# A change to a kernel

A Trainium2 kernel in Tile. Each change is traced through the code before it is run; then its result is given, and at the end why.

## The inputs

From the reference program:

~~~python
kernel_name = 'mk_flamingo_gated_d2_seqx_r4_4bfe82'
~~~

The reference program's inputs, by name, type and shape:

~~~text
x: float32 [4, 1024, 256]
ctx_1024: float32 [4, 77, 256]
mask_BxS2_bf0: bool [4, 77]
g_xattn: float32 [2]
g_ffn: float32 [2]
L0_xattn_Wq_c: float32 [256, 256]
L0_xattn_bq_c: float32 [256]
L0_xattn_Wk_s: float32 [256, 256]
L0_xattn_bk_s: float32 [256]
L0_xattn_Wv_s: float32 [256, 256]
L0_xattn_bv_s: float32 [256]
L0_xattn_Wq_s: float32 [256, 256]
L0_xattn_bq_s: float32 [256]
L0_xattn_Wk_c: float32 [256, 256]
L0_xattn_bk_c: float32 [256]
L0_xattn_Wv_c: float32 [256, 256]
L0_xattn_bv_c: float32 [256]
L0_xattn_Wg: float32 [256, 512]
L0_xattn_bg: float32 [256]
L0_ffn_Wr: float32 [256, 8]
L0_ffn_Wi: float32 [8, 256, 256]
L0_ffn_Wo: float32 [8, 256, 256]
L1_xattn_W: float32 [256, 256]
L1_xattn_b: float32 [256]
L1_ffn_w1_w: float32 [1024, 256]
L1_ffn_w1_s: float32 [1024]
L1_ffn_w2_w: float32 [1024, 256]
L1_ffn_w2_s: float32 [1024]
L1_ffn_h1_w: float32 [1024, 1024]
L1_ffn_h1_s: float32 [1024]
L1_ffn_h2_w: float32 [1024, 1024]
L1_ffn_h2_s: float32 [1024]
L1_ffn_w3_w: float32 [256, 1024]
L1_ffn_w3_s: float32 [256]
~~~

## The kernel

This version passes the check below. Parts that the changes do not touch are left out, as marked.

~~~python
from contextlib import ExitStack
import concourse.bass as bass
import concourse.tile as tile
from concourse import mybir
from concourse._compat import with_exitstack
from concourse.masks import make_identity
F32 = mybir.dt.float32
F32R = mybir.dt.float32r
I32 = mybir.dt.int32
U8 = mybir.dt.uint8
AF = mybir.ActivationFunctionType
ALU = mybir.AluOpType
AX = mybir.AxisListType
P = 128
NB, S, D = 4, 1024, 256
L = 77
NL = NB * L
E = 8
HID = 1024
DK = D // P
HK = HID // P
T4 = 4
TOK = T4 * P
NBLK = NB * S // TOK
PER_B = S // TOK
EPS = 1e-5
BIASES = ["L0_xattn_bk_s", "L0_xattn_bv_s", "L0_xattn_bq_s", "L0_xattn_bv_c", "L0_xattn_bq_c",
          "L0_xattn_bk_c", "L1_xattn_b"]
SCALES = ["L1_ffn_w1_s", "L1_ffn_w2_s", "L1_ffn_h1_s", "L1_ffn_h2_s"]
COL = {n: DK * i for i, n in enumerate(BIASES)}
COL |= {n: DK * len(BIASES) + HK * i for i, n in enumerate(SCALES)}
NCOL = DK * len(BIASES) + HK * len(SCALES)
# ... lines 33 to 41 stand in the diff
        for i, (lhsT, rhs) in enumerate(pairs):
            nc.tensor.matmul(o, lhsT=lhsT, rhs=rhs, start=i == 0, stop=i == len(pairs) - 1)
    def mm3(o, pairs):
        mm(o, [p for (lh, ll), (rh, rl) in pairs for p in ((lh, rh), (lh, rl), (ll, rh))])
    def parts(pool, shape, tag, name, bufs=None):
        kw = {} if bufs is None else {"bufs": bufs}
        return tuple(
            pool.tile(shape, F32R, tag=f"{tag}{s}", name=f"{name}{s}", **kw) for s in "hl"
        )
    def both(pair, f):
        return tuple(f(t) for t in pair)
    def over_free(v, n):
        return v.rearrange("(o d) -> o d", o=1).broadcast_to([n, v.shape[0]])
    def rows(t):
        return t.rearrange("(k p) o -> p k o", p=P)
    ident = const.tile([P, P], F32, name="ident")
    make_identity(nc, ident)
    vecs = const.tile([P, NCOL], F32, name="vecs")
# ... lines 60 to 72 stand in the diff
        )
        nc.vector.tensor_scalar(
            y.bitcast(I32), t.bitcast(I32), -1.0, float(0x5F3759DF), ALU.mult, ALU.add
        )
        for _ in range(3):
            nc.vector.tensor_tensor(t, y, y, ALU.mult)
# ... lines 79 to 119 stand in the diff
        nc.vector.tensor_reduce(mx, scores, AX.X, ALU.max)
        nc.vector.tensor_tensor(
            s, scores, mx.unsqueeze(2).to_broadcast([P, T4, L]), ALU.subtract
        )
        nc.scalar.activation(s, s, AF.Exp, scale=scale)
        sm = pool.tile([P, T4], F32, tag="sum", name=f"sum_{name}")
        nc.vector.tensor_reduce(sm, s, AX.X, ALU.add)
        rc = pool.tile([P, T4], F32, tag="rc", name=f"rc_{name}")
        nc.vector.reciprocal(rc, sm)
        nc.vector.tensor_tensor(s, s, rc.unsqueeze(2).to_broadcast([P, T4, L]), ALU.mult)
        return s
    def attention(pool, xT, kT, b, add, scale, name):
        sp = ps(f"sp_{name}")
        mm3(sp[:L, :], [
            (both(kT, lambda t: t[:, k, b * L : (b + 1) * L]), both(xT, lambda t: t[:, k, :]))
            for k in range(DK)
        ])
        sT = pool.tile([L, TOK], F32, tag="sT", name=f"sT_{name}")
        nc.scalar.activation(sT, sp[:L, :], AF.Identity, bias=add)
        sc = ps(f"sc_{name}")[:, : T4 * L].rearrange("p (t l) -> p t l", l=L)
        for t in range(T4):
            nc.tensor.transpose(sc[:, t, :], sT[:, t * P : (t + 1) * P], ident[:L, :L])
        return softmax(pool, sc, scale, name)
    def transposed(pool, att, name):
        pt = ps(f"pat_{name}")
        for t in range(T4):
            nc.tensor.transpose(pt[:L, t * P : (t + 1) * P], att[:, t, :], ident)
        aT = parts(pool, [L, TOK], "aT", f"aT_{name}")
        nc.scalar.copy(aT[0], pt[:L, :])
        nc.vector.tensor_tensor(aT[1], pt[:L, :], aT[0], ALU.subtract)
        return aT
    def load(pool, name, shape, src, eng=None, dt=F32):
# ... lines 152 to 173 stand in the diff
    wkT = square("Wk_sT")
    wq_c = square("Wq_c")
    load_x(0)
    load_x(1)
    wqT = square("Wq_sT")
    wk_c = square("Wk_c")
    wvT = square("Wv_sT")
    wgT = load(ca, "wgT", [P, 2 * DK, D], rows(a["WgT"]))
    wvcT = square("Wv_cT", ca)
    bvs_bc = load(cs, "bvs_bc", [L, D], over_free(a["L0_xattn_bv_s"], L))
    bvc_bc = load(ca, "bvc_bc", [L, D], over_free(a["L0_xattn_bv_c"], L))
    bg_bc = load(ca, "bg_bc", [L, D], over_free(a["L0_xattn_bg"], L))
    gates = const.tile([P, 4], F32, name="gates")
    nc.sync.dma_start(out=gates[:, 0:2], in_=over_free(a["g_xattn"], P))
    nc.sync.dma_start(out=gates[:, 2:4], in_=over_free(a["g_ffn"], P))
    interp = load(ca, "interp", [L, S], a["interp"], nc.gpsimd, F32R)
    for i in range(2, 4):
        load_x(i)
    w1x_raw = load(cs, "w1x_raw", [P, DK, D], rows(a["L1_xattn_WT"]))
    wr_raw = load(cs, "wr_raw", [P, DK, E], rows(a["L0_ffn_Wr"]))
# ... lines 194 to 207 stand in the diff
            pp = ps(f"p_{name}_{j}")[:, :NL]
            mm(pp, [(w[:, k, j * P : (j + 1) * P], src[:, k, :]) for k in range(DK)])
            if bias is None:
                nc.scalar.copy(o[:, j, :], pp)
            elif relu:
                nc.vector.tensor_scalar(o[:, j, :], pp, col(bias, j), 0.0, ALU.add, ALU.max)
            else:
                nc.vector.tensor_scalar(o[:, j, :], pp, col(bias, j), None, ALU.add)
        return o
    kT = context_proj(cs, wkT, ctxT, "kT", "L0_xattn_bk_s")
    aT0 = split(ca, context_proj(cs, wq_c, kT, "aT0"), "aT0s")
    qT = context_proj(cs, wqT, ctxT, "qT", "L0_xattn_bq_s")
    bT0 = split(ca, context_proj(cs, wk_c, qT, "bT0"), "bT0s")
    vT = context_proj(cs, wvT, ctxT, "vT", "L0_xattn_bv_s")
    cb = ca.tile([L, 2 * NB], F32, name="cb")
    pcb = ps("pcb")
    for b in range(NB):
        sl = slice(b * L, (b + 1) * L)
        mm(pcb[:L, b : b + 1],
           [(kT[:, k, sl], col("L0_xattn_bq_c", k)) for k in range(DK)])
        mm(pcb[:L, NB + b : NB + b + 1],
           [(qT[:, k, sl], col("L0_xattn_bk_c", k)) for k in range(DK)])
    nc.scalar.copy(cb, pcb[:L, : 2 * NB])
    vg = parts(ca, [L, NB, 2 * D], "vg", "vg")
    for b in range(NB):
        sl = slice(b * L, (b + 1) * L)
        pv = ps(f"pv_{b}")
        mm(pv[:L, :D], [(ctxT[:, k, sl], wvT[:, k, :]) for k in range(DK)])
        tmp = cs.tile([L, 2 * D], F32, tag="tmp", name=f"v_{b}")
        nc.vector.tensor_tensor(tmp[:, :D], pv[:L, :D], bvs_bc, ALU.add)
        nc.vector.tensor_scalar(tmp[:, :D], tmp[:, :D], gh[:L], None, ALU.mult)
        pg = ps(f"pg1_{b}")
        mm(pg[:L, :D], [(vT[:, k, sl], wgT[:, k, :]) for k in range(DK)])
# ... lines 241 to 273 stand in the diff
                (both(bT0, lambda t: t[:, k, b * L : (b + 1) * L]),
                 both(xnT, lambda t: t[:, k, :])) for k in range(DK)
            ])
            nc.vector.tensor_reduce(m2[:, j : j + 1], p2[:L, :], AX.X, ALU.max)
            p2s.append(p2)
            xns.append(xn)
        dq = cb[:, NB + b : NB + b + 1]
        n2 = wa.tile([L, 1], F32, tag="n2", name=f"n2_{b}")
        nc.vector.tensor_reduce(n2, m2, AX.X, ALU.max)
        nc.vector.tensor_tensor(n2, n2, dq, ALU.add)
        nc.vector.tensor_tensor(n2, dq, n2, ALU.subtract)
        nc.vector.tensor_scalar(n2, n2, SC0, None, ALU.mult)
        t2 = wa.tile([L, PER_B], F32, tag="t2", name=f"t2_{b}")
        s2 = wa.tile([L, S], F32, tag="s2", name=f"s2_{b}", bufs=1)
        for j in range(PER_B):
            nc.scalar.activation(
                s2[:, j * TOK : (j + 1) * TOK], p2s[j][:L, :], AF.Exp, bias=n2, scale=SC0,
                accum_out=t2[:, j : j + 1],
            )
        r2 = wa.tile([L, 1], F32, tag="r2", name=f"r2_{b}")
        nc.vector.tensor_reduce(r2, t2, AX.X, ALU.add)
        nc.vector.reciprocal(r2, r2)
        state["a", b] = xns, atts, s2, r2
    def a_back(b):
        xns, atts, s2, r2 = state.pop(("a", b))
        nt = PER_B * T4
        s2T = wa.tile([P, nt, L], F32, tag="s2T", name=f"s2T_{b}", bufs=1)
        for j in range(PER_B):
            pt = ps(f"ps2T_{b}_{j}")[:, : T4 * L].rearrange("p (t l) -> p t l", l=L)
            for t in range(T4):
                c = (j * T4 + t) * P
                nc.tensor.transpose(pt[:, t, :], s2[:, c : c + P], ident[:L, :L])
            nc.scalar.copy(s2T[:, j * T4 : (j + 1) * T4, :], pt)
        def turned(src, name):
            pt = ps(f"p_{name}")
            for k in range(DK):
                nc.tensor.transpose(
                    pt[:, k * L : (k + 1) * L], src[:, k * P : (k + 1) * P], ident[:L, :L]
                )
            o = wa.tile([P, DK, L], F32, tag="turned", name=name)
            nc.scalar.copy(o, pt[:, : DK * L].rearrange("p (k l) -> p k l", l=L))
            return o
        pu = ps(f"pu_{b}")
        mm(pu[:L, :D], [(s2T[:, t, :], xns[t // T4][t % T4]) for t in range(nt)])
        u = wa.tile([L, D], F32, tag="u", name=f"u_{b}", bufs=1)
        nc.vector.tensor_scalar(u, pu[:L, :D], r2, None, ALU.mult)
        uT = turned(u, f"uT_{b}")
        pr = ps(f"pr_{b}")
# ... lines 322 to 338 stand in the diff
                pa = ps(f"pa_{i}_{t}")
                tc_ = slice(t * P, (t + 1) * P)
                if t % 2 == 0:
                    pb = ps(f"pb_{i}_{t}")
                sub = pb[:, (t % 2) * D : (t % 2 + 1) * D]
                mm(sub, [(interp[:, c], s[:, :D]) for s in ngs])
                mm(pa, [(aT[0][:, tc_], vg[0][:, b, :]), (aT[0][:, tc_], vg[1][:, b, :]),
                        (aT[1][:, tc_], vg[0][:, b, :])] + [(interp[:, c], s) for s in ngs])
                g = wa.tile([P, D], F32, tag="gate", name=f"gate_{i}_{t}")
# ... lines 348 to 390 stand in the diff
            return eq
        lg, mx = new("lg"), new("lm", 1)
        nc.vector.tensor_reduce(mx, pl, AX.X, ALU.max)
        nc.vector.tensor_tensor(lg, pl, wide(mx), ALU.subtract)
        one = first_of(lg, "f1")
        rest = new("rest")
        nc.vector.scalar_tensor_tensor(rest, one, -3.0e38, lg, ALU.mult, ALU.add)
        two = first_of(rest, "f2")
        w, sm, rc = new("w"), new("ws", 1), new("wr", 1)
        nc.scalar.activation(w, lg, AF.Exp)
        nc.vector.tensor_reduce(sm, w, AX.X, ALU.add)
        nc.vector.reciprocal(rc, sm)
# ... lines 403 to 456 stand in the diff
            )
    def low_bits():
        w = CH
        while w > 1:
            w //= 2
            nc.vector.tensor_tensor(
                bits[:, :w], bits[:, :w], bits[:, w : 2 * w], ALU.bitwise_or
            )
        nc.vector.tensor_scalar(bits[:, 0:1], bits[:, 0:1], 0xFFF, None, ALU.bitwise_and)
        f = const.tile([P, 2], F32, name="wider")
        nc.vector.tensor_copy(f[:, 0:1], bits[:, 0:1])
        nc.vector.tensor_scalar(f[:, 0:1], f[:, 0:1], 0.0, None, ALU.is_gt)
        nc.gpsimd.memset(f[:, 1:2], 1.0)
        pw = ps("pwider")
        mm(pw[:1, :1], [(f[:, 0:1], f[:, 1:2])])
# ... lines 472 to 487 stand in the diff
            return hi, lo
        h = []
        for o in range(HK):
            osl = slice(o * P, (o + 1) * P)
            p1, p2 = ps(f"p1_{i}_{o}"), ps(f"p2f_{i}_{o}")
            for p, n in ((p1, "w1"), (p2, "w2")):
                mm(p, [(fw[n][:, k, osl], v[:, k, :]) for k in range(DK) for v in xnT])
            s = wd.tile([P, TOK], F32, tag="act", name=f"silu_{i}_{o}")
            nc.scalar.activation(s, p1, AF.Silu, scale=col("L1_ffn_w1_s", o))
# ... lines 497 to 503 stand in the diff
                ph = ps(f"p{n}_{i}_{o}")
# ... lines 505 to 519 stand in the diff
            return w
        h = hp.tile([P, HK, TOK], F32, tag="h", name=f"h0_{i}")
        for o in range(HK):
            p1, p2 = ps(f"p1_{i}_{o}"), ps(f"p2f_{i}_{o}")
            for p, n in ((p1, "w1"), (p2, "w2")):
                w = stream(n, o)
                mm(p, [(w[:, k, :], xnT[:, k, :]) for k in range(DK)])
            s = wd.tile([P, TOK], F32, tag="act", name=f"silu_{i}_{o}")
            nc.scalar.activation(s, p1, AF.Silu, scale=col("L1_ffn_w1_s", o))
            nc.vector.scalar_tensor_tensor(
                h[:, o, :], p2, col("L1_ffn_w2_s", o), s, ALU.mult, ALU.mult
            )
        for n in ("h1", "h2"):
            g = hp.tile([P, HK, TOK], F32, tag="h", name=f"{n}_{i}")
            for o in range(HK):
                w = stream(n, o)
                ph = ps(f"p{n}_{i}_{o}")
                mm(ph, [(w[:, k, :], h[:, k, :]) for k in range(HK)])
                nc.scalar.activation(g[:, o, :], ph, AF.Gelu, scale=col(f"L1_ffn_{n}_s", o))
            h = g
        w3 = [stream("w3", o) for o in range(DK)]
        for t in range(0, T4, 2):
            po = ps(f"pdo_{i}_{t}").rearrange("p (t d) -> p t d", d=D)
            for f in range(2):
                c = slice((t + f) * P, (t + f + 1) * P)
# ... lines 545 to 596 stand in the diff
    pos = (np.arange(S, dtype=f) + f(0.5)) * f(L / S) - f(0.5)
    pos = np.clip(pos, f(0.0), f(L - 1))
    lo = np.floor(pos).astype(np.int32)
    hi = np.minimum(lo + 1, L - 1)
    w = (pos - lo.astype(f)).astype(f)
    m = np.zeros((L, S), f)
    np.add.at(m, (lo, np.arange(S)), f(1.0) - w)
    np.add.at(m, (hi, np.arange(S)), w)
    return m
def kernel(**inputs):
    import numpy as np
    import concourse.bacc as bacc
    from concourse.bass_utils import run_bass_kernel_spmd
    v = {k: np.asarray(i) for k, i in inputs.items()}
    def columns(name):
        return v[name].reshape(-1, P).T
    arrays = {
        "x": v["x"].reshape(NB * S, D),
        "ctx": v["ctx_1024"],
        "ctxT": v["ctx_1024"].reshape(NL, D).T,
        "mask": v["mask_BxS2_bf0"].reshape(NL),
        "maskT": v["mask_BxS2_bf0"].T,
        "g_xattn": v["g_xattn"],
        "g_ffn": v["g_ffn"],
        "vecs": np.concatenate([columns(n) for n in BIASES + SCALES], axis=1),
        "interp": _interp_matrix(),
        "Wk_sT": v["L0_xattn_Wk_s"].T,
# ... lines 624 to 632 left out
    for n in ("L0_xattn_bv_s", "L0_xattn_bv_c", "L0_xattn_bg", "L0_ffn_Wr", "L0_ffn_Wo",
              "L1_ffn_w3_s"):
# ... lines 635 to 639 left out
    for name, arr in arrays.items():
        arr = np.ascontiguousarray(arr)
        fed[f"in_{name}"] = arr
        aps[name] = nc.dram_tensor(
            f"in_{name}", arr.shape, mybir.dt.from_np(arr.dtype), kind="ExternalInput"
        ).ap()
    o = nc.dram_tensor("out_x", (NB * S, D), F32, kind="ExternalOutput").ap()
# ... lines 647 to 649 left out
    return r.results[0]["out_x"].reshape(NB, S, D)
~~~

## The check

Each version is built for the chip and then run in the instruction-level simulator with its race detector on. The run must end, and the outputs must be finite and agree with the reference within bounds. A version can fail by a data race, a semaphore race, a deadlock, NaN or inf, wrong values, a read of memory that it has not written, or a refusal by the build. The simulator fills memory that was never written with NaN and refuses most reads of bytes that still belong to an earlier tile. Tile gives a tile its slot at its first write; tiles of one tag take their slots in the order in which the code first writes them, while other ready work may be reordered; a deadlock over slots is found when the kernel is built.

## Change 1, to the kernel above

~~~diff
--- before.py
+++ after.py
@@ -33,9 +33,13 @@
 @with_exitstack
 def flamingo(ctx: ExitStack, tc: tile.TileContext, a: dict, out: bass.AP):
     nc = tc.nc
-    const = ctx.enter_context(tc.tile_pool(name="const", bufs=1))
-    small = ctx.enter_context(tc.tile_pool(name="small", bufs=4))
+    def opened(stack, name, bufs, side="right"):
+        return stack.enter_context(
+            tc.tile_pool(name=name, bufs=bufs, side=side, reuse_waits="tile")
+        )
+    const = opened(ctx, "const", 1, "left")
     psum = ctx.enter_context(tc.tile_pool(name="psum", bufs=8, space=bass.MemoryType.PSUM))
+    dram = ctx.enter_context(tc.tile_pool(name="dram", bufs=1, space=bass.MemoryType.DRAM))
     def ps(name):
         return psum.tile([P, 512], F32, tag="ps", name=name)
     def mm(o, pairs):
@@ -60,13 +64,11 @@
     nc.sync.dma_start(out=vecs, in_=a["vecs"])
     def col(name, i):
         return vecs[:, COL[name] + i : COL[name] + i + 1]
-    x = [const.tile([P, T4, D], F32, tag=f"x{i}", name=f"x{i}") for i in range(NBLK)]
-    def load_x(i):
-        nc.sync.dma_start(
-            out=x[i], in_=a["x"][i * TOK : (i + 1) * TOK].rearrange("(t p) d -> p t d", p=P)
-        )
-    def inverse_root(var, n, name):
-        v, t, y = (small.tile([P, n], F32, tag=tag, name=f"{tag}_{name}") for tag in ("v", "t", "y"))
+    def block(t, i):
+        return t[i * TOK : (i + 1) * TOK].rearrange("(t p) d -> p t d", p=P)
+    kept = dram.tile([NB * S, D], F32, name="kept")
+    def inverse_root(ln, var, n, name):
+        v, t, y = (ln.tile([P, n], F32, tag=tag, name=f"{tag}_{name}") for tag in ("v", "t", "y"))
         nc.vector.tensor_scalar(v, var, EPS, None, ALU.add)
         nc.vector.tensor_scalar(
             t.bitcast(I32), v.bitcast(I32), 1, None, ALU.logical_shift_right
@@ -79,41 +81,48 @@
             nc.vector.scalar_tensor_tensor(t, t, -0.5, v, ALU.mult, ALU.mult)
             nc.vector.scalar_tensor_tensor(y, t, 1.5, y, ALU.add, ALU.mult)
         return y
-    def layernorm(ln, i, what, whole=False, rows_of=None):
-        name = f"{what}_{i}"
-        st = small.tile([P, T4, 6], F32, tag="st", name=f"st_{name}")
-        mv = small.tile([P, T4, 2], F32, tag="mv", name=f"mv_{name}")
-        for t in range(T4):
-            nc.vector.bn_stats(out=st[:, t, :], in_=x[i][:, t, :])
-            nc.vector.bn_aggr(out=mv[:, t, :], in_=st[:, t, :])
-        rs = inverse_root(mv[:, :, 1], T4, name)
-        if rows_of:
-            xn = rows_of.tile([P, T4, D], F32, tag="xn", name=f"xn_{name}", bufs=4)
-            xn = [xn[:, t, :] for t in range(T4)]
-        else:
-            xn = [ln.tile([P, D], F32, tag="xn", name=f"xn_{name}_{t}", bufs=2) for t in range(T4)]
-        for t in range(T4):
-            nc.vector.tensor_scalar(
-                xn[t], x[i][:, t, :], mv[:, t, 0:1], rs[:, t : t + 1],
-                ALU.subtract, ALU.mult,
-            )
-        if whole:
-            xnT = ln.tile([P, DK, TOK], F32, tag="xnTh", name=f"xnT_{name}")
-        else:
-            xnT = parts(ln, [P, DK, TOK], "xnT", f"xnT_{name}")
-        for k in range(DK):
-            pt = ps(f"pt_{name}_{k}")
+    def layernorm(ln, xs, name, whole=False, rows_of=None):
+        n = len(xs) * T4
+        st = ln.tile([P, n, 6], F32, tag="st", name=f"st_{name}")
+        mv = ln.tile([P, n, 2], F32, tag="mv", name=f"mv_{name}")
+        for c, x in enumerate(xs):
             for t in range(T4):
-                nc.tensor.transpose(
-                    pt[:, t * P : (t + 1) * P], xn[t][:, k * P : (k + 1) * P], ident
+                m = c * T4 + t
+                nc.vector.bn_stats(out=st[:, m, :], in_=x[:, t, :])
+                nc.vector.bn_aggr(out=mv[:, m, :], in_=st[:, m, :])
+        rs = inverse_root(ln, mv[:, :, 1], n, name)
+        nm = ln.tile([P, n], F32, tag="nm", name=f"nm_{name}")
+        nc.vector.scalar_tensor_tensor(nm, mv[:, :, 0], -1.0, rs, ALU.mult, ALU.mult)
+        for c, x in enumerate(xs):
+            if rows_of:
+                xn = rows_of.tile([P, T4, D], F32, tag="xn", name=f"xn_{name}_{c}")
+                xn = [xn[:, t, :] for t in range(T4)]
+            else:
+                xn = [ln.tile([P, D], F32, tag="xn", name=f"xn_{name}_{c}_{t}", bufs=2)
+                      for t in range(T4)]
+            for t in range(T4):
+                m = c * T4 + t
+                nc.scalar.activation(
+                    xn[t], x[:, t, :], AF.Identity, bias=nm[:, m : m + 1], scale=rs[:, m : m + 1]
                 )
             if whole:
-                nc.scalar.copy(xnT[:, k, :], pt)
+                xnT = ln.tile([P, DK, TOK], F32, tag="xnTh", name=f"xnT_{name}_{c}")
             else:
-                hi, lo = xnT
-                nc.scalar.copy(hi[:, k, :], pt)
-                nc.vector.tensor_tensor(lo[:, k, :], pt, hi[:, k, :], ALU.subtract)
-        return xn, xnT
+                xnT = parts(ln, [P, DK, TOK], "xnT", f"xnT_{name}_{c}", bufs=xnt_bufs[0])
+            for k in range(DK):
+                pt = ps(f"pt_{name}_{c}_{k}")
+                for t in range(T4):
+                    nc.tensor.transpose(
+                        pt[:, t * P : (t + 1) * P], xn[t][:, k * P : (k + 1) * P], ident
+                    )
+                if whole:
+                    nc.scalar.copy(xnT[:, k, :], pt)
+                else:
+                    hi, lo = xnT
+                    nc.scalar.copy(hi[:, k, :], pt)
+                    nc.vector.tensor_tensor(lo[:, k, :], pt, hi[:, k, :], ALU.subtract)
+            yield xn, xnT
+    xnt_bufs = [3]
     def softmax(pool, scores, scale, name):
         s = pool.tile([P, T4, L], F32, tag="sm", name=f"sm_{name}")
         mx = pool.tile([P, T4], F32, tag="mx", name=f"mx_{name}")
@@ -152,22 +161,22 @@
         t = pool.tile(shape, dt, name=name)
         (eng or nc.sync).dma_start(out=t, in_=src)
         return t
-    def split(pool, src, name):
-        pair = parts(pool, list(src.shape), name, name)
+    def split(pool, src, name, bufs=None):
+        pair = parts(pool, list(src.shape), name, name, bufs)
         nc.scalar.copy(pair[0], src)
         nc.vector.tensor_tensor(pair[1], src, pair[0], ALU.subtract)
         return pair
-    def opened(stack, name, bufs, side="right"):
-        return stack.enter_context(
-            tc.tile_pool(name=name, bufs=bufs, side=side, reuse_waits="tile")
-        )
-    upto_c, upto_b, upto_a, setup = ExitStack(), ExitStack(), ExitStack(), ExitStack()
-    cm = opened(upto_c, "cm", 1)
-    ln = opened(upto_c, "ln", 2)
+    upto_b, upto_a, setup = ExitStack(), ExitStack(), ExitStack()
+    cc = opened(ctx, "cc", 1)
+    xp = opened(upto_b, "xp", 1)
+    ln = opened(upto_b, "ln", 2)
     cb_ = opened(upto_b, "cb_", 1)
-    sb = opened(upto_b, "sb", 2)
-    ca = opened(upto_a, "ca", 1)
-    cs = opened(setup, "cs", 1)
+    ca = opened(upto_a, "ca", 1, "left")
+    cs = opened(setup, "cs", 1, "left")
+    xs = {}
+    def load_x(i):
+        xs[i] = xp.tile([P, T4, D], F32, tag="x", name=f"x{i}", bufs=3 * PER_B)
+        nc.sync.dma_start(out=xs[i], in_=block(a["x"], i))
     def square(name, pool=None):
         return load(pool or cs, f"w_{name}", [P, DK, D], rows(a[name]))
     ctxT = load(cs, "ctxT", [P, DK, NL], rows(a["ctxT"]))
@@ -194,14 +203,15 @@
     mask = cs.tile([P, NL], U8, name="mask")
     nc.sync.dma_start(out=mask, in_=over_free(a["mask"], P))
     maskT = load(cs, "maskT", [L, NB], a["maskT"], dt=U8)
-    cv_raw = load(cs, "cv_raw", [L, NB, D], a["ctx"].rearrange("b l d -> l b d"))
-    for i in range(4, NBLK):
+    s3 = load(cc, "s3", [P, D], over_free(a["L1_ffn_w3_s"], P))
+    for i in range(4, 6):
         load_x(i)
     tg = const.tile([P, 4], F32, name="tg")
     nc.scalar.activation(tg, gates, AF.Tanh)
     GX0, GX1, GF0, GF1 = (tg[:, i : i + 1] for i in range(4))
     gh = const.tile([P, 1], F32, name="gh")
     nc.vector.tensor_scalar(gh, GX0, 0.5, None, ALU.mult)
+    nc.vector.tensor_scalar(s3, s3, GF1, None, ALU.mult)
     def context_proj(pool, w, src, name, bias=None, relu=False):
         o = pool.tile([P, DK, NL], F32, name=name)
         for j in range(DK):
@@ -241,33 +251,32 @@
         nc.scalar.copy(tmp[:, D:], pg[:L, :D])
         nc.scalar.copy(vg[0][:, b, :], tmp)
         nc.vector.tensor_tensor(vg[1][:, b, :], tmp, vg[0][:, b, :], ALU.subtract)
-    w1x = split(cm, w1x_raw, "w1x")
-    ypT = split(cm, context_proj(cs, w1x_raw, ctxT, "ypT", "L1_xattn_b", relu=True), "ypTs")
+    w1x = split(cc, w1x_raw, "w1x")
+    ypT = split(cc, context_proj(cs, w1x_raw, ctxT, "ypT", "L1_xattn_b", relu=True), "ypTs")
     mf = cs.tile([P, NL], F32, name="mf")
     nc.vector.tensor_copy(mf, mask)
     every = cs.tile([P, NB], F32, name="every")
     nc.vector.tensor_reduce(every, mf.rearrange("p (b l) -> p b l", l=L), AX.X, ALU.min)
     nc.vector.tensor_scalar(every, every, -3.0e38, -3.0e38, ALU.mult, ALU.add)
-    mb = cm.tile([L, NB], F32, name="mb")
+    mb = cc.tile([L, NB], F32, name="mb")
     nc.vector.tensor_copy(mb, maskT)
     nc.vector.tensor_tensor(mb, mb, every[:L], ALU.mult)
-    nc.vector.tensor_scalar(cv_raw, cv_raw, GX1[:L], None, ALU.mult)
-    cv = split(cm, cv_raw, "cv")
     rank = cb_.tile([P, E], F32, name="rank")
     for e in range(E):
         nc.gpsimd.memset(rank[:, e : e + 1], float(E - e))
     wr = split(cb_, wr_raw, "wr")
     we = parts(cb_, [P, DK, E, D], "we", "we")
     setup.close()
-    wa = opened(upto_a, "wa", 2)
-    xa = opened(upto_a, "xa", 4)
+    sb = opened(upto_b, "sb", 2)
+    wa = opened(upto_a, "wa", 2, "left")
+    xa = opened(upto_a, "xa", 4, "left")
     SC0 = 1.0 / 16.0
     state = {}
     def a_front(b):
         xns, atts, p2s = [], [], []
         m2 = wa.tile([L, PER_B], F32, tag="m2", name=f"m2_{b}")
-        for j in range(PER_B):
-            xn, xnT = layernorm(ln, b * PER_B + j, "a", rows_of=xa)
+        blocks = [xs[b * PER_B + j] for j in range(PER_B)]
+        for j, (xn, xnT) in enumerate(layernorm(ln, blocks, f"a{b}", rows_of=xa)):
             atts.append(attention(wa, xnT, aT0, b, cb[:, b : b + 1], SC0, f"a_{b}_{j}"))
             p2 = ps(f"p2_{b}_{j}")
             mm3(p2[:L, :], [
@@ -322,17 +331,16 @@
         mm(pr[:L, :D], [(uT[:, k, :], wvcT[:, k, :]) for k in range(DK)])
         row = wa.tile([L, D], F32, tag="row", name=f"row_{b}", bufs=1)
         nc.vector.tensor_tensor(row, pr[:L, :D], bvc_bc, ALU.add)
-        ng = wa.tile([L, 2 * D], F32, tag="tmp", name=f"ng_{b}")
+        ng = wa.tile([L, 2 * D], F32, tag="ngf", name=f"ng_{b}", bufs=1)
         nc.vector.tensor_scalar(ng[:, :D], row, gh[:L], -1.0, ALU.mult, ALU.mult)
         rT = turned(row, f"rT_{b}")
         pg = ps(f"pg2_{b}")
         mm(pg[:L, :D], [(rT[:, k, :], wgT[:, DK + k, :]) for k in range(DK)])
         nc.vector.tensor_tensor(ng[:, D:], pg[:L, :D], bg_bc, ALU.add)
-        ngs = parts(wa, [L, 2 * D], "ng", f"ngs_{b}", bufs=1)
-        nc.scalar.copy(ngs[0], ng)
-        nc.vector.tensor_tensor(ngs[1], ng, ngs[0], ALU.subtract)
+        ngs = split(wa, ng, "ng", 1)
         for j in range(PER_B):
             i = b * PER_B + j
+            x = xs[i]
             aT = transposed(wa, atts[j], f"a_{i}")
             for t in range(T4):
                 c = slice((j * T4 + t) * P, (j * T4 + t + 1) * P)
@@ -348,43 +356,48 @@
                 nc.scalar.activation(g, pa[:, D:], AF.Tanh, scale=0.5)
                 nc.vector.scalar_tensor_tensor(g, g, 1.0, pa[:, :D], ALU.add, ALU.mult)
                 nc.vector.scalar_tensor_tensor(g, sub, -2.0, g, ALU.mult, ALU.add)
-                nc.gpsimd.tensor_tensor(x[i][:, t, :], x[i][:, t, :], g, ALU.add)
+                nc.gpsimd.tensor_tensor(x[:, t, :], x[:, t, :], g, ALU.add)
     def expert_weights(e):
-        wiT = wa.tile([P, DK, D], F32, tag="wiT", name=f"wiT_{e}", bufs=1)
+        wiT = sb.tile([P, DK, D], F32, tag="wiT", name=f"wiT_{e}", bufs=1)
         nc.sync.dma_start(out=wiT, in_=rows(a["L0_ffn_WiT"][e]))
-        wo = wa.tile([P, DK, D], F32, tag="wo", name=f"wo_{e}", bufs=1)
+        wo = sb.tile([P, DK, D], F32, tag="wo", name=f"wo_{e}", bufs=1)
         nc.sync.dma_start(out=wo, in_=rows(a["L0_ffn_Wo"][e]))
         pw = ps(f"pw_{e}")
         for j in range(DK):
             mm(pw[:, j * D : (j + 1) * D],
                [(wiT[:, k, j * P : (j + 1) * P], wo[:, k, :]) for k in range(DK)])
-        w = wa.tile([P, DK, D], F32, tag="wef", name=f"wef_{e}", bufs=1)
-        nc.vector.tensor_scalar(
-            w, pw.rearrange("p (j d) -> p j d", d=D), GF0, None, ALU.mult
+        w = sb.tile([P, DK, D], F32, tag="wef", name=f"wef_{e}", bufs=1)
+        nc.scalar.activation(
+            w, pw.rearrange("p (j d) -> p j d", d=D), AF.Copy, scale=GF0
         )
         nc.scalar.copy(we[0][:, :, e, :], w)
         nc.vector.tensor_tensor(we[1][:, :, e, :], w, we[0][:, :, e, :], ALU.subtract)
-    def b_front(i):
-        _, xnT = layernorm(ln, i, "b")
-        pl8 = ps(f"pl8_{i}")
-        mm3(pl8[:E, :], [(both(wr, lambda t: t[:, k, :]), both(xnT, lambda t: t[:, k, :]))
-                         for k in range(DK)])
-        l8 = sb.tile([E, TOK], F32, tag="l8", name=f"l8_{i}", bufs=1)
-        nc.scalar.copy(l8, pl8[:E, :])
-        pl = ps(f"pl_{i}")[:, : T4 * E].rearrange("p (t e) -> p t e", e=E)
-        for t in range(T4):
-            nc.tensor.transpose(pl[:, t, :], l8[:, t * P : (t + 1) * P], ident[:E, :E])
+    def b_front(b):
+        blocks = [xs[b * PER_B + j] for j in range(PER_B)]
+        NT = PER_B * T4
+        pl = ps(f"pl_{b}")[:, : NT * E].rearrange("p (t e) -> p t e", e=E)
+        xnTs = []
+        for j, (_, xnT) in enumerate(layernorm(ln, blocks, f"b{b}")):
+            pl8 = ps(f"pl8_{b}_{j}")
+            mm3(pl8[:E, :], [(both(wr, lambda t: t[:, k, :]), both(xnT, lambda t: t[:, k, :]))
+                             for k in range(DK)])
+            l8 = sb.tile([E, TOK], F32, tag="l8", name=f"l8_{b}_{j}", bufs=1)
+            nc.scalar.copy(l8, pl8[:E, :])
+            for t in range(T4):
+                nc.tensor.transpose(pl[:, j * T4 + t, :], l8[:, t * P : (t + 1) * P],
+                                    ident[:E, :E])
+            xnTs.append(xnT)
         def new(tag, n=E):
-            return sb.tile([P, T4, n] if n > 1 else [P, T4], F32, tag=tag, name=f"{tag}_{i}")
+            return sb.tile([P, NT, n] if n > 1 else [P, NT], F32, tag=tag, name=f"{tag}_{b}")
         def wide(v):
-            return v.unsqueeze(2).to_broadcast([P, T4, E])
+            return v.unsqueeze(2).to_broadcast([P, NT, E])
         def first_of(v, tag):
             m = new(f"{tag}m", 1)
             nc.vector.tensor_reduce(m, v, AX.X, ALU.max)
             eq = new(f"{tag}e")
             nc.vector.tensor_tensor(eq, v, wide(m), ALU.is_equal)
             nc.vector.tensor_tensor(
-                eq, eq, rank.unsqueeze(1).to_broadcast([P, T4, E]), ALU.mult
+                eq, eq, rank.unsqueeze(1).to_broadcast([P, NT, E]), ALU.mult
             )
             nc.vector.tensor_reduce(m, eq, AX.X, ALU.max)
             nc.vector.tensor_tensor(eq, eq, wide(m), ALU.is_equal)
@@ -403,54 +416,74 @@
         nc.vector.tensor_tensor(one, one, two, ALU.add)
         nc.vector.tensor_tensor(w, w, one, ALU.mult)
         nc.vector.tensor_tensor(w, w, wide(rc), ALU.mult)
-        state["b", i] = xnT, w
+        for j in range(PER_B):
+            state["b", b * PER_B + j] = xnTs[j], w[:, j * T4 : (j + 1) * T4, :]
     def b_back(i):
         xnT, w = state.pop(("b", i))
+        x = xs[i]
         for t in range(T4):
+            far = None
             for e in range(0, E, 2):
                 pe = ps(f"pe_{i}_{t}_{e}")
                 mm3(pe, [(both(xnT, lambda v: v[:, k, t * P : (t + 1) * P]),
                           both(we, lambda v: v[:, k, e : e + 2, :].rearrange("p e d -> p (e d)")))
                          for k in range(DK)])
                 for f in range(2):
-                    nc.vector.scalar_tensor_tensor(
-                        x[i][:, t, :], pe[:, f * D : (f + 1) * D],
-                        w[:, t, e + f : e + f + 1], x[i][:, t, :], ALU.mult, ALU.add,
-                    )
-    def c_front(i):
-        b = i // PER_B
-        _, xnT = layernorm(ln, i, "c")
-        xpT = parts(wc, [P, DK, TOK], "xpT", f"xpT_{i}", bufs=1)
+                    src, wt = pe[:, f * D : (f + 1) * D], w[:, t, e + f : e + f + 1]
+                    if e + f in (3, 5, 7):
+                        y = sb.tile([P, D], F32, tag="ey", name=f"ey_{i}_{t}_{e}", bufs=3)
+                        nc.scalar.activation(y, src, AF.Copy, scale=wt)
+                        if far is not None:
+                            nc.gpsimd.tensor_tensor(y, y, far, ALU.add)
+                        far = y
+                    else:
+                        nc.vector.scalar_tensor_tensor(
+                            x[:, t, :], src, wt, x[:, t, :], ALU.mult, ALU.add,
+                        )
+            nc.gpsimd.tensor_tensor(x[:, t, :], x[:, t, :], far, ALU.add)
+        nc.sync.dma_start(out=block(kept, i), in_=x)
+    def c_block(wc, i, x):
+        b, name = i // PER_B, f"c_{i}"
+        if i % PER_B == 0:
+            cv = wc.tile([L, D], F32, tag="cv", name=f"cv_{b}", bufs=1)
+            nc.sync.dma_start(out=cv, in_=a["ctx"][b])
+            nc.vector.tensor_scalar(cv, cv, GX1[:L], None, ALU.mult)
+            state["cv"] = split(wc, cv, "cvs", 1)
+        cv = state["cv"]
+        ((_, xnT),) = layernorm(wc, [x], name)
+        xpT = [None] * DK
         for j in range(DK):
             px = ps(f"px_{i}_{j}")
             mm3(px, [(both(w1x, lambda v: v[:, k, j * P : (j + 1) * P]),
                       both(xnT, lambda v: v[:, k, :])) for k in range(DK)])
-            f = wc.tile([P, TOK], F32, tag="xpf", name=f"xpf_{i}_{j}")
+            f = wc.tile([P, TOK], F32, tag="act", name=f"xpf_{i}_{j}")
             nc.scalar.activation(f, px, AF.Relu, bias=col("L1_xattn_b", j))
-            nc.vector.tensor_copy(xpT[0][:, j, :], f)
-            nc.vector.tensor_tensor(xpT[1][:, j, :], f, xpT[0][:, j, :], ALU.subtract)
-        state["c", i] = attention(wc, xpT, ypT, b, mb[:, b : b + 1], 1.0, f"c_{i}")
-    def c_back(i):
-        b = i // PER_B
-        aT = transposed(wc, state.pop(("c", i)), f"c_{i}")
+            xpT[j] = split(wc, f, "xpT", 2)
+        sp = ps(f"sp_{name}")
+        mm3(sp[:L, :], [
+            (both(ypT, lambda t: t[:, k, b * L : (b + 1) * L]), xpT[k]) for k in range(DK)
+        ])
+        sT = wc.tile([L, TOK], F32, tag="sT", name=f"sT_{name}")
+        nc.scalar.activation(sT, sp[:L, :], AF.Identity, bias=mb[:, b : b + 1])
+        sc = ps(f"sc_{name}")[:, : T4 * L].rearrange("p (t l) -> p t l", l=L)
+        for t in range(T4):
+            nc.tensor.transpose(sc[:, t, :], sT[:, t * P : (t + 1) * P], ident[:L, :L])
+        aT = transposed(wc, softmax(wc, sc, 1.0, name), name)
         for t in range(0, T4, 2):
             po = ps(f"pco_{i}_{t}").rearrange("p (t d) -> p t d", d=D)
             for f in range(2):
                 c = slice((t + f) * P, (t + f + 1) * P)
-                mm3(po[:, f, :], [(both(aT, lambda v: v[:, c]), both(cv, lambda v: v[:, b, :]))])
-            nc.vector.tensor_tensor(x[i][:, t : t + 2, :], x[i][:, t : t + 2, :], po, ALU.add)
+                mm3(po[:, f, :], [(both(aT, lambda v: v[:, c]), cv)])
+            nc.vector.tensor_tensor(x[:, t : t + 2, :], x[:, t : t + 2, :], po, ALU.add)
     weights = {"w1": (DK, HID), "w2": (DK, HID), "h1": (HK, HID), "h2": (HK, HID), "w3": (HK, D)}
-    order = ("w1", "w2", "w3", "h1", "h2")
     wsrc = {n: rows(a[f"L1_ffn_{n}_wT"]) for n in weights}
     fw = {}
     CH = 1024
-    def ffn_weight(n):
+    def ffn_bits(n):
         ks, o = weights[n]
-        fw[n] = wf.tile([P, ks, o], F32R, name=n)
-        nc.gpsimd.dma_start(out=fw[n], in_=wsrc[n])
         step = CH // o
         for k in range(0, ks, step):
-            raw = wraw.tile([P, step, o], F32, tag="raw", name=f"raw_{n}_{k}")
+            raw = sb.tile([P, step, o], F32, tag="raw", name=f"raw_{n}_{k}")
             nc.sync.dma_start(out=raw, in_=wsrc[n][:, k : k + step, :])
             nc.vector.tensor_tensor(
                 bits, bits, raw.rearrange("p k o -> p (k o)").bitcast(I32), ALU.bitwise_or
@@ -472,16 +505,18 @@
         flag = const.tile([1, 1], I32, name="flag")
         nc.vector.tensor_copy(flag, pw[:1, :1])
         return nc.values_load(flag[:1, :1], min_val=0, max_val=P)
-    def finish(i, t, po, s3=None):
-        y = wd.tile([P, 2, D], F32, tag="y", name=f"y_{i}_{t}", bufs=2)
+    def finish(wd, i, t, po, x):
+        y = wd.tile([P, 2, D], F32, tag="act", name=f"y_{i}_{t}")
         nc.vector.tensor_tensor(y, po, s3.unsqueeze(1).to_broadcast([P, 2, D]), ALU.mult)
-        nc.vector.tensor_tensor(y, y, x[i][:, t : t + 2, :], ALU.add)
+        nc.vector.tensor_tensor(
+            x[:, t : t + 2, :], y, x[:, t : t + 2, :], ALU.add
+        )
         r = i * TOK + t * P
         nc.sync.dma_start(
-            out=out[r : r + 2 * P].rearrange("(t p) d -> p t d", p=P), in_=y
-        )
-    def d_two_passes(i, xnT):
-        def halves(f, o, name):
+            out=out[r : r + 2 * P].rearrange("(t p) d -> p t d", p=P), in_=x[:, t : t + 2, :]
+        )
+    def d_two_passes(hp, wd, i, xnT, x):
+        def halves(f, name):
             hi, lo = parts(hp, [P, TOK], "h", name)
             nc.vector.tensor_copy(hi, f)
             nc.vector.tensor_tensor(lo, f, hi, ALU.subtract)
@@ -497,7 +532,7 @@
             nc.vector.scalar_tensor_tensor(
                 s, p2, col("L1_ffn_w2_s", o), s, ALU.mult, ALU.mult
             )
-            h.append(halves(s, o, f"h0_{i}_{o}"))
+            h.append(halves(s, f"h0_{i}_{o}"))
         for n in ("h1", "h2"):
             g = []
             for o in range(HK):
@@ -505,15 +540,15 @@
                 mm(ph, [(fw[n][:, k, o * P : (o + 1) * P], v) for k in range(HK) for v in h[k]])
                 s = wd.tile([P, TOK], F32, tag="act", name=f"{n}_{i}_{o}")
                 nc.scalar.activation(s, ph, AF.Gelu, scale=col(f"L1_ffn_{n}_s", o))
-                g.append(halves(s, o, f"{n}s_{i}_{o}"))
+                g.append(halves(s, f"{n}s_{i}_{o}"))
             h = g
         for t in range(0, T4, 2):
             po = ps(f"pdo_{i}_{t}").rearrange("p (t d) -> p t d", d=D)
             for f in range(2):
                 c = slice((t + f) * P, (t + f + 1) * P)
                 mm(po[:, f, :], [(v[:, c], fw["w3"][:, k, :]) for k in range(HK) for v in h[k]])
-            finish(i, t, po, s3)
-    def d_whole(i, xnT):
+            finish(wd, i, t, po, x)
+    def d_whole(hp, wd, i, xnT, x):
         def stream(n, o):
             w = wd.tile([P, weights[n][0], P], F32, tag="stream", name=f"{n}w_{i}_{o}", bufs=4)
             nc.sync.dma_start(out=w, in_=wsrc[n][:, :, o * P : (o + 1) * P])
@@ -545,52 +580,63 @@
                 for o in range(DK):
                     mm(po[:, f, o * P : (o + 1) * P],
                        [(h[:, k, c], w3[o][:, k, :]) for k in range(HK)])
-            finish(i, t, po, s3)
+            finish(wd, i, t, po, x)
+    bits = sb.tile([P, CH], I32, name="bits", bufs=1)
+    nc.gpsimd.memset(bits, 0)
     a_front(0)
+    for e in range(E):
+        expert_weights(e)
+    a_front(1)
+    a_back(0)
     for b in range(NB):
-        for e in range(b * E // NB, (b + 1) * E // NB):
-            expert_weights(e)
+        if b + 2 < NB:
+            for j in range(PER_B * (b + 2), PER_B * (b + 3)):
+                if j not in xs:
+                    load_x(j)
+            a_front(b + 2)
         if b + 1 < NB:
-            a_front(b + 1)
-        else:
-            b_front(0)
-        a_back(b)
-    upto_a.close()
-    wf = opened(ctx, "wf", 1, "left")
-    wraw = opened(upto_b, "wraw", 2)
-    bits = cm.tile([P, CH], I32, name="bits")
-    nc.gpsimd.memset(bits, 0)
-    s3 = load(const, "s3", [P, D], over_free(a["L1_ffn_w3_s"], P))
-    nc.vector.tensor_scalar(s3, s3, GF1, None, ALU.mult)
-    for n in ("w1", "w2", "w3", "h1"):
-        ffn_weight(n)
-    for i in range(NBLK):
-        if i + 1 < NBLK:
-            b_front(i + 1)
-        b_back(i)
+            a_back(b + 1)
+        if b + 2 == NB:
+            upto_a.close()
+            wf = opened(ctx, "wf", 1, "left")
+            for n, (ks, o) in weights.items():
+                fw[n] = load(wf, n, [P, ks, o], wsrc[n], nc.gpsimd, F32R)
+        b_front(b)
+        for j in range(PER_B):
+            b_back(b * PER_B + j)
+        for n in (("h1",), ("h2",), ("w1", "w2", "w3"), ())[b]:
+            ffn_bits(n)
+        if b + 2 == NB:
+            wider = low_bits()
     upto_b.close()
-    wf = opened(ctx, "wf2", 1, "left")
-    wc = wraw = opened(upto_c, "wc", 2)
-    ffn_weight("h2")
-    wider = low_bits()
-    c_front(0)
-    for i in range(NBLK):
-        if i + 1 < NBLK:
-            c_front(i + 1)
-        c_back(i)
-    upto_c.close()
+    def reload(pool, i):
+        x = pool.tile([P, T4, D], F32, tag="x", name=f"x{i}", bufs=3)
+        nc.sync.dma_start(out=x, in_=block(kept, i))
+        return x
+    xnt_bufs[0] = 1
     with tc.If(wider == 0) as cmp:
-        with tc.tile_pool(name="hp", bufs=2 * HK) as hp, tc.tile_pool(name="wd", bufs=3) as wd, tc.tile_pool(name="ld", bufs=1) as ld:
-            nxt = layernorm(ld, 0, "d")[1]
+        with ExitStack() as two:
+            hp, wd, wc, xq = (opened(two, *k) for k in
+                              (("hp", 2 * HK - 1), ("wd", 2), ("wc", 1), ("xq", 1)))
+            x = {i: reload(xq, i) for i in range(2)}
+            nxt = None
+            for i in range(-1, NBLK):
+                cur = nxt
+                if i + 1 < NBLK:
+                    if i + 2 < NBLK and i >= 0:
+                        x[i + 2] = reload(xq, i + 2)
+                    c_block(wc, i + 1, x[i + 1])
+                    nxt = next(layernorm(wc, [x[i + 1]], f"d{i + 1}"))[1]
+                if i >= 0:
+                    d_two_passes(hp, wd, i, cur, x[i])
+    with cmp.Else():
+        with ExitStack() as four:
+            hp, wd, wc, xq = (opened(four, *k) for k in
+                              (("hpe", 2), ("wde", 2), ("wce", 1), ("xqe", 1)))
             for i in range(NBLK):
-                cur = nxt
-                d_two_passes(i, cur)
-                if i + 1 < NBLK:
-                    nxt = layernorm(ld, i + 1, "d")[1]
-    with cmp.Else():
-        with tc.tile_pool(name="hp", bufs=2) as hp, tc.tile_pool(name="wd", bufs=3) as wd, tc.tile_pool(name="le", bufs=2) as ld:
-            for i in range(NBLK):
-                d_whole(i, layernorm(ld, i, "e", whole=True)[1])
+                x = reload(xq, i)
+                c_block(wc, i, x)
+                d_whole(hp, wd, i, next(layernorm(wc, [x], f"e{i}", whole=True))[1], x)
 def _interp_matrix():
     import numpy as np
     f = np.float32
~~~

### Trace

1. The hunks in order.
- Pools: `opened` moves up, `small` goes, a DRAM pool is added.
- Resident `x` tiles go; `block` and `kept` (DRAM) arrive; `inverse_root` takes a pool.
- `layernorm` becomes a generator over a list of blocks, with a new tag `nm`, ScalarE normalising, and `xnT` bufs from `xnt_bufs`.
- `split` gains `bufs`; pools `cc`, `xp` (tag `x`, 6 slots); `ca` and `cs` move left.
- `cv_raw` goes, `s3` moves to `cc`, blocks 4 and 5 load early.
- `w1x`, `ypT`, `mb` go to `cc`; `sb` opens after setup.
- `a_front` uses the generator; `ng` gets tag `ngf`.
- `expert_weights` moves to `sb`; `b_front` works per batch; `b_back` splits experts over engines and stores to `kept`; `c_block` merges phase C; `ffn_bits`.
- `finish` updates `x` in place; the d functions take pools.
- Driver: new order, `bits` in `sb`, `low_bits` inside the loop, rewritten If/Else.

2. Slots of `x` (6). Loads 0..5 come before the loop. At b=0, j=4,5 are in `xs`, so there is no load. At b=1, blocks 6 and 7 load. Blocks 0 and 1 are last read by the `kept` stores in `b_back(0)` and `b_back(1)` at b=0, earlier in the code. Two slots come free without needing 6 or 7.

3. Tag `xn` in `xa` (4 slots). Order: a_front(0) holds 2, a_front(1) holds 4, a_back(0) reads batch 0's in `pu`, a_front(2), a_back(1), a_front(3), a_back(2), a_back(3). The peak is 4. `s2` with bufs=1 is written by a_front(1) before a_back(0) reads batch 0's; the base order did the same, so the question is whether a_back(0) needs anything behind it. Its `s2` transposes need a PSUM slot and, by the order within tag `ps`, the first writes of a_front(1)'s `ps` tiles, none of which needs `s2_1`. a_front(1) holds two `p2` tiles, two `sc` tiles and transients out of 8, so a slot is free and `s2_0` is released.

4. Closing `upto_a`. At b=2, `b + 1 < NB` runs a_back(3), then `upto_a.close()`. No later user of `ca`, `wa` or `xa` appears. Left side: const, ca, cs (closed), wa, xa, then wf after closing. Right side: cc, xp, ln, cb_, sb. Both stacks close in order.

5. `xnT` in `ln` (3 slots per half). `b_front(b)` keeps two until `b_back`. Each a_front pair is consumed at once and precedes b_front in the code. The next a_front has one free slot, and more after the `b_back` calls. No cycle. `pl` stays live over two blocks and takes 64 columns; its eight transposes overwrite disjoint columns, and nothing accumulates there.

6. Tag `ey` (3 slots). For each t: y at e=3, then y at 5 adds `far`, then y at 7 adds `far`, then `x += far`. Experts 0,1,2,4,6 go through VectorE, so all eight are counted once. GpSimd operands are `y`, `far`, `x`, all SBUF; PSUM `src` is read by ScalarE or VectorE only. `wt` is a [P,1] fp32 slice of `w`. Copy with a pointer scale is new; the Trainium skill, "ScalarE activation tables", says the table does not change what the instruction takes, pointers included, though Copy gets its own operand handling. This is an open refusal risk, not a shown one.

7. Who writes `bits` before `low_bits`? memset 0, h1 at b=0, h2 at b=1, w1/w2/w3 at b=2, then `low_bits()` at b=2. All five weights are covered. For w3, step=4 and ks=8, giving raw [P,4,256]=1024. Tag `raw` holds 4 KiB tiles in two slots.

8. `kept`. All eight blocks are stored in `b_back`, and `reload` reads the same `block(kept, i)`. It is a pool tile, so the store and load are tracked accesses of one tile.

9. Reloads in the If branch (3 slots). x0 and x1 load first. i=-1: no reload, C on x0. i=0: reload x2, C on x1, D on x0. i=1: reload x3 needs x0, which `finish` released at i=0. i=5 reloads x7; i=6 and i=7 do not reload. All indices are present.

10. `xnT` in `wc`, `xnt_bufs[0] = 1`. At i=-1: `c_0` takes the slot and the `px` matmuls release it; `d0` then takes it as `nxt`. At i=0: `c_block(1)` writes `xnT_c_1` with the same tags `xnTh` and `xnTl`. That waits for the `p1`/`p2` matmuls of `d_two_passes(0)`, which read `cur`. These come later in the code but Tile may move ready work ahead. What do they need?

11. They need `ps` slots: `p1_0_o` and `p2f_0_o` carry tag `ps`, and tiles of one tag are first written in code order. `px_1_0` is first written by `mm3(px, ... both(xnT, ...))`, which reads `xnT_c_1`. The chain runs: `xnT_c_1` needs the only slot; `xnT_d0` holds it until `p1_0_*` are written; `p1_0_0` follows `px_1_0` in tag order; `px_1_0` needs `xnT_c_1`. The cycle closes whatever the schedule.

12. Can a second slot break it? `parts(..., bufs=xnt_bufs[0])` reads the list when the generator runs, after the assignment to 1, and the pool `wc` also has bufs 1. Both layernorm calls pass `wc` and tag `"xnT"`. Even two slots would fall short, since `d1` is also written before `d_two_passes(0)`. The base kept one slot safe by computing `nxt` after `d_two_passes`; that order is gone. This is a deadlock over slots, found at build.

13. Tag `h` with 15 slots per half. The h0 layer holds 8; every h1 output reads all eight. Outputs 0..6 take 7 more. Output 7's matmul writes PSUM and releases the eight before `halves` needs a slot. Fifteen suffices.

14. Else branch. `c_block` makes `xnTh` (F32R, bufs 1), released by `px`. The whole layernorm reuses tag `xnTh` with pool bufs 1 and is read by `d_whole` before the next block. No cycle there. `xn` with 2 slots and 4 tiles per block: k=0 transposes all four t before k=1. xn2 needs xn0 released by `pt_1`, whose first write follows `pt_0`'s first write only, so reordering resolves it.

15. Space in the If branch, KiB per partition: wf 8+8+32+32+8=88; hp 30×2=60; xq 12; wd 4; wc about xn 2, xnT 8, act 2, xpT 8, sT 2, sm 1.2, aT 4, cv 3, so 31; cc about 1+4+4.9=10; const about 1. Total about 206 against roughly 208. In bytes: 90112+61440+12288+4096=167936; cc 1024+4096+4928+32=10080; wc 2048+8192+2048+8192+2048+1248+4096+3072+about 400=31344; const about 850. Sum about 210200 against about 212,800, so it fits narrowly. Phase B with wf: 88 + x 24 + ln xnT 24 + xn 2 + we 32 + cc 10 + sb (wiT, wo, wef 6, l8 2, ey 3, raw 8, bits 4, small about 4) 27 = about 208. Bytes: 90112+24576+24576+2048+32768+10080+23552=207712, plus small sb tags about 3600, ln stats 900, const 850, wr 160: about 213200. This lies at the limit, whose exact value the Trainium skill gives only approximately; lines 403 to 456 hide no more, but padding is unknown.

16. Weighing. The slot cycle of steps 10 to 12 is certain on every schedule and is reported at build. A space refusal in phase B and the Copy pointer scale are possible and could come first, but neither is shown. The forecast is a deadlock.

Verdict before the run: it deadlocks (chance of passing: 6 in 100).

### Result

The version deadlocked.

~~~text
DeadlockException: Deadlock detected!
Tile x3_4726 (needed by I-4727, InstDMACopy from kernel.py::614) is waiting for a slot of tag 'x' of pool 'xq' (bufs=3); all of that tag's slots are held by x0_3781, x1_3783, x2_3969.
Tile cv_2_6249 (needed by I-6250, InstDMACopy from kernel.py::449) is waiting for a slot of tag 'cv' of pool 'wc' (bufs=1); all of that tag's slots are held by cv_1_4728.
Tile cvsh_4731 (needed by I-4733, InstTensorCopy from kernel.py::166) is waiting for a slot of tag 'cvsh' (without tag= or offset=, a tile's tag is its name) of pool 'wc' (bufs=1); all of that tag's slots are held by cvsh_3788.
Tile xnT_c_1_0h_4006 (needed by I-4013, InstTensorCopy from kernel.py::122) is waiting for a slot of tag 'xnTh' of pool 'wc' (bufs=1); all of that tag's slots are held by xnT_d0_0h_3953.
If the tiles on a line above must be live at the same time, raise bufs= for their tag or give some of them another tag.
  line 693, in kernel: with tile.TileContext(nc) as tc:
~~~

## Trying a fix

Steps 10 and 11 found it: xnT_c_1_0h waits for the slot of tag xnTh held by xnT_d0_0h; the x3, cv_2 and cvsh lines queue behind. Running d_two_passes(i) first ends that hold, whereas two more xnT pairs would overrun step 15's space.

~~~diff
--- before.py
+++ after.py
@@ -623,4 +623,6 @@
             for i in range(-1, NBLK):
                 cur = nxt
+                if i >= 0:
+                    d_two_passes(hp, wd, i, cur, x[i])
                 if i + 1 < NBLK:
                     if i + 2 < NBLK and i >= 0:
@@ -628,6 +630,4 @@
                     c_block(wc, i + 1, x[i + 1])
                     nxt = next(layernorm(wc, [x[i + 1]], f"d{i + 1}"))[1]
-                if i >= 0:
-                    d_two_passes(hp, wd, i, cur, x[i])
     with cmp.Else():
         with ExitStack() as four:
~~~

Every reader of xnT_d0 now stands before the first write of xnT_c_1, so one slot per half serves in turn. The three slots of x and the single cv slots also release in code order. No tile is added, so the space total stays as it was. What remains is a second fault hidden by the build failure: the Copy with a pointer scale, or a race seen only in the simulator. Chance of passing: 82 in 100.

The patched version passed the check.

The run confirms that moving `d_two_passes` first ends the deadlock and that phase B, `kept` and the Copy scale pass the build and simulator; the patched version was not run on a chip. "two more xnT pairs" counts one too many: one more pair suffices by count, though by step 15's sums its 8192 bytes already overrun the space. The patch orders more than needed: it puts all of block i's `d_two_passes` before the work on block i+1 in the code, whereas for this slot only the `p1`/`p2` loop, which reads `cur`, had to come first.

## Why change 1 failed

The rule that decides the case comes from the check: tiles of one tag are first written in code order. It places the `ps` tiles of the `p1`/`p2` loop behind those of `px`, whose matmuls read the waiting tile. The message does not print this link; it follows from the code.

The original kernel took `nxt` after `d_two_passes`, and its phase C had ended before phase D began, so the two never shared a slot.

On a chip. The build stops while the instructions are being ordered, so no program exists and nothing reaches a chip.

The trace in hindsight. Steps 10 and 11 decided it.

Step 12 is false in "Even two slots would fall short": the `px` matmuls release block 1's tile before `d1` is written, so two tiles are live at most (not run).

Step 15 overcounts: "small sb tags about 3600" is 5×256×2 + 5×32×2 = 2880, and "ln stats 900" is 768. The total is about 212400, under about 212,800, not "about 213200".

Step 8 assumed that the builder tracks `kept`. The patched version keeps that store and reload, the phase B pools and Copy with a pointer scale, so these doubts close for the build and simulator.

To carry over. When work for the next block is moved ahead of the current block's consumer, list the tiles of each shared tag that are live at once and compare with `bufs`. Check whether the holder's last reader sits behind the waiting tile in another tag's write order, such as `ps`.
